# A change to a kernel

A Trainium2 kernel in raw Bass for eight cores. Each change is traced through the code before it is run; then its result is given, and at the end why.

## The inputs

From the reference program:

~~~python
kernel_name = 'mk_macaron_d1_jaxref_1024_1448ea'
def setup_inputs(seed: int = 0):
    np.random.seed(seed)
    _w = jnp.asarray
    def _L0_attn_setup():
        import jax, jax.numpy as jnp
        import numpy as np
        DIM = 1024
        DIM_HEAD = 128
        HEADS = 8
        DIM_INNER = DIM_HEAD * HEADS
        key = jax.random.key(seed)
        k_x, k_qkv, k_out = jax.random.split(key, 3)
        x = jax.random.normal(k_x, (2, 2048, DIM), dtype=jnp.float32)
        gamma = jnp.ones((DIM,), dtype=jnp.float32)
        w_qkv = jax.random.uniform(k_qkv, (DIM_INNER * 3, DIM), dtype=jnp.float32, minval=-1.0, maxval=1.0) / np.sqrt(DIM)
        w_out = jax.random.uniform(k_out, (DIM, DIM_INNER), dtype=jnp.float32, minval=-1.0, maxval=1.0) / np.sqrt(DIM_INNER)
        return {'x': x, 'gamma': gamma, 'w_qkv': w_qkv, 'w_out': w_out}
    _L0_attn_in = _L0_attn_setup()
    def _L0_ffn_setup():
        import jax, jax.numpy as jnp
        import numpy as np
        LORA_DIM = 16
        LORA_TOKEN_INDEX = 1
        B, S, D, H = (4, 2048, 1024, 4096)
        key = jax.random.key(seed)
        ks = jax.random.split(key, 6)
        x = jax.random.normal(ks[0], (B, S, D), dtype=jnp.float32)
        W1 = jax.random.normal(ks[1], (H, D), dtype=jnp.float32) * 0.02
        b1 = jnp.zeros((H,), dtype=jnp.float32)
        W2 = jax.random.normal(ks[2], (D, H), dtype=jnp.float32) * 0.02
        b2 = jnp.zeros((D,), dtype=jnp.float32)
        scale = jnp.asarray(0.001, dtype=jnp.float32)
        return {'x': x, 'W1': W1, 'b1': b1, 'W2': W2, 'b2': b2, 'scale': scale}
    _L0_ffn_in = _L0_ffn_setup()
    _d = {
        "L0_attn_x": _L0_attn_in["x"],
        "L0_attn_gamma": _L0_attn_in["gamma"],
        "L0_attn_w_qkv": _L0_attn_in["w_qkv"],
        "L0_attn_w_out": _L0_attn_in["w_out"],
        "L0_ffn_W1": _L0_ffn_in["W1"],
        "L0_ffn_b1": _L0_ffn_in["b1"],
        "L0_ffn_W2": _L0_ffn_in["W2"],
        "L0_ffn_b2": _L0_ffn_in["b2"],
        "L0_ffn_scale": _L0_ffn_in["scale"],
    }
    _x0 = _d["L0_attn_x"]
    _d["L0_attn_x"] = jax.random.normal(jax.random.fold_in(jax.random.key(seed), 1), (16, 2048, 1024), dtype=_x0.dtype)
    del _x0
    return _d
~~~

## The kernel

This version passes the check below. Parts that the changes do not touch are left out, as marked.

~~~python
import contextlib
import numpy as np
import ml_dtypes
import concourse.bass as bass
import concourse.mybir as mybir
F32 = mybir.dt.float32
BF16 = mybir.dt.bfloat16
AF = mybir.ActivationFunctionType
ALU = mybir.AluOpType
AX = mybir.AxisListType
bfnp = ml_dtypes.bfloat16
DM = 1024
S = 2048
BPC = 2
H = 4096
CC = 8
HC = 32
DH = 128
HEADS = 8
NHALF = 2
HPH = 4
SCALE_ATTN = DH ** -0.5
CUSH = 30.0
NT = 1024
LN_EPS = 1e-5
QO0, K0, V0 = 0, 5 * S, 8 * S
NSLAB = 24
SLABW = 4096
SM_B1, SM_GAM, SM_B2, SM_SCALE, SM_W = 0, HC, HC + CC, HC + 2 * CC, HC + 2 * CC + 1
def host_constants():
    c = {}
    c["ident_bf"] = np.eye(128, dtype=bfnp)
    c["mean_bf"] = np.full((128, 128), 1.0 / DM, bfnp)
    c["ones_bf"] = np.ones((128, 128), bfnp)
    c["part_bf"] = np.full((128, 128), 1.0 / 32, bfnp)
    c["mean_f32"] = np.full((128, 128), 1.0 / DM, np.float32)
    j = np.arange(128)[None, :]
    k = np.arange(128)[:, None]
    c["tri_bf"] = np.where(j >= k, 0.0, -1e30).astype(bfnp)
    cols = np.zeros((128, 6), np.float32)
    cols[:, 0] = LN_EPS
    cols[:, 1] = 1e-30
    for i in range(4):
        cols[32 * i, 2 + i] = 1.0
    c["cols_f32"] = cols
    return c
class Sig:
    def __init__(self, sem, step, known):
        self.sem, self.step, self.known = sem, step, known
        self.seen, self.n = {}, 0
    def up(self, key):
        self.n += self.step
        self.seen[key] = self.n
        return self.step
    def at(self, key):
        return self.known[key] if self.known is not None else 1
COMPUTE_SIGS = (
    "sum_mm", "sq_mm", "tr_mm", "even_mm", "h_mm", "m_mm", "proj_mm", "nrm_mm", "s_mm", "rs_mm", "pv_mm", "op_mm",
    "sq", "musq", "lnv", "rstd", "lt_ev", "odd", "gelu", "ev", "proj_ev", "nsq", "bnd_mm", "nmask", "nln", "nsqrt", "exp", "b2h",
    "add", "var", "sub", "xnd", "nmax", "nprod", "nneg", "recip", "hi", "lo", "comb", "take", "oaev", "resa", "wbt", "zero",
    "tsum", "ssum", "rad", "rap", "addp", "xnp",
)
DMA_SIGS = ("ini", "late", "xs0", "xs1", "xs2", "fl0", "fl1", "wc0", "wc1", "wc2", "last") + tuple(
    f"xl{i}" for i in range(8)) + tuple(f"st{i}" for i in range(8)) + tuple(
    f"sp{i}" for i in range(4)) + tuple(f"rl{i}" for i in range(3))
def fresh(st, seq, ti):
    return ti == 0 and not (st == "f1" and seq > 0)
def quads(st, seq, ti, p):
    if ti == 1 and p == 0:
        return [(n, nh) for nh in range(2) for n in range(3)] + [(3, 0), (3, 1)]
    if fresh(st, seq, ti) and p == 0:
        first = [(0, 0), (1, 0), (0, 1), (1, 1)]
    else:
        first = [(0, 0), (0, 1), (1, 0), (1, 1)]
    return first + [(n, nh) for n in range(2, 4) for nh in range(2)]
def next_norms(st, seq, ti):
    if ti == 0:
        return (st, seq, NT), (st, seq, NT + 512)
    if st == "f1":
        return ("at", seq, 0), ("at", seq, 512)
    if seq + 1 < BPC:
        return ("f1", seq + 1, 0), ("f1", seq + 1, 512)
    return None
AT_SLABS = [(hh, n) for hh in range(NHALF) for n in (2, 0, 1)] + [(0, 3), (1, 3)]
FEED = [(seq, st, idx) for seq in range(BPC) for st in ("f1", "f2") for idx in range(16)]
RAW_POS = (0, 1, 2, 0, 1, 0, 2, 1)
SUM_POS = {4: 2, 5: 1, 6: 0, 7: 2}
SUMS = ("S2", "S1", "S3", "S4")
PRODUCTS = ((0, "raw", 0, 0), (1, "raw", 1, 1), (0, "sum", 0, 4), (2, "sum", 1, 3),
            (0, "sum", 2, 5), (2, "sum", 3, 2), (0, "raw", 3, 6))
OUT_OF = ((0, 0), (0, 0), (0, 1), (1, 1), (1, 1), (0, 1), (1, 0))
FINAL_POS = {(0, 0): 1, (0, 1): 5, (1, 0): 6, (1, 1): 4}
NE = 6
def slot_of(st, seq, pos):
    return (pos - seq - (st == "f2")) % 3
def dram_slab(idx):
    p, n = divmod(idx, 8)
    return 2 * n + p if n < 4 else 8 + 4 * p + n - 4
def ev_no(f, ti, p, j, pos):
    return EV_NO[f, ti, p, j, pos]
EVICTED = ((0, 2, 3, 4), (0, 2, 3, 4, 6))
ON_DVE = ((1, 5, 6), (1, 5))
BIASED = (0, 2, 4, 6)
EV_KEYS = [((st, seq), ti, p, j, pos) for seq in range(BPC) for st in ("f1", "f2") for ti in range(2)
           for p in range(2) for j in range(4) for pos in EVICTED[p]]
EV_NO = {key: n for n, key in enumerate(EV_KEYS)}
AHEAD = 3
UNITS = [(h, qb) for h in range(HEADS) for qb in range(4)]
FIRST = [("v", 0, t) for t in range(8)]
# ... lines 110 to 112 left out
LATER = []
# ... lines 114 to 116 left out
HALVES = [(6, 4, 5, 5)] * 5 + [(6, 3, 4, 3), (6, 3, 3, 0), (0, 0, 6, 10)]
OPS = sum(HALVES[-1]) // 2
NORM_AFTER = (3.5, 6, 7, 7, 7, 4.5, 5, 3.5)
BOUND_AFTER = ((5.5, 7, 8.5), (10, 12, 13.5), (10.5, 12.5, 14), (10.5, 12.5, 14), (10.5, 12.5, 14), (7.5, 8.5, 9.5), (8, 9.5, 10.5),
               (6, 7.5, 8.5))
class Order:
    def __init__(self):
        self.items, self.now, self.due, self.open = [], 0.0, [], False
    def settle(self):
        later = []
        for t, item in sorted(self.due, key=lambda d: d[0]):
            held = self.open and item[0] in ("norm", "bound")
            held |= item[0] in ("bound", "root", "shift") and any(
                i[0] in ("norm", "bound", "root") and i[-1] == item[-1] for _, i in later)
            if t <= self.now and not held:
                self.items.append(item)
            else:
                later.append((t, item))
        self.due = later
    def hurry(self, ui):
        self.items += [item for t, item in self.due if item[0] in ("comb", "tail") and item[3] == ui]
        self.due = [d for d in self.due if not (d[1][0] in ("comb", "tail") and d[1][3] == ui)]
    def add(self, item, time):
        self.items.append(item)
        self.now += time
        self.settle()
    def after(self, time, item):
        self.due.append((self.now + time, item))
    def half(self, kind, h, nb, half):
        self.open = half == 0
        self.add(("op" if kind == "op" else "proj", kind, h, nb, half), 1.0)
        if half == 1 and kind in "qk":
            if h >= 2:
                self.after((6.0, 4.5, 3.0, 1.5)[nb], ("sq", kind, h, nb))
            elif nb == 3:
                for i in range(4):
                    self.after(1.5, ("sq", kind, h, i))
# ... lines 154 to 158 left out
def attn_order():
    o = Order()
    for group in FIRST:
        for half in range(2):
# ... lines 163 to 166 left out
    for ui, (h, qb) in enumerate(UNITS):
# ... lines 168 to 172 left out
        for kt in range(nkt):
            while todo and len(scored) <= AHEAD:
                u, k = todo.pop(0)
                o.add(("s",) + UNITS[u] + (k, g, u), 0.2)
                scored.append((u, k, g))
                g += 1
            u, k, gi = scored.pop(0)
            assert (u, k) == (ui, kt)
            o.add(("pv", h, qb, kt, gi, ui), 0.25)
            if kt == 1:
                o.hurry(ui - 1)
            if kt % 8 == 7 or kt == nkt - 1:
                o.add(("sum", h, qb, kt // 8, gi, ui), 0.25 * (kt % 8 + 1) / 4)
            while put < (HALVES[h][qb] * (kt + 1) + nkt - 1) // nkt:
                o.half(*(ops if h == HEADS - 1 else later).pop(0))
# ... lines 188 to 200 left out
AT_SQ_ACT = {g: ((1024, 1536)[g // 4], 2 * (g % 4)) for g in range(8)}
AT_SQ_PE = {g + 2: v for g, v in AT_SQ_ACT.items()}
AT_MEAN = {5: 1024, 9: 1536}
AT_MUSQ = {5: 1024, 9: 1536}
AT_RSTD = {6: 1024, 13: 1536}
SCHED = attn_order()
S_BANK = (0, 1, 2)
SUM_OF = {i[4]: (i[5], i[3] // 8) for i in SCHED if i[0] == "pv"}
RING = 12
LAST_G = {i[5]: i[4] for i in SCHED if i[0] == "pv"}
LAST_PROJ = [i[1:4] for i in SCHED if i[0] == "proj"][-1]
def emit(tables):
    nc = bass.Bass("TRN2", target_bir_lowering=False, dynamic_dma_scratch_size=8192)
    C = host_constants()
    xT = nc.dram_tensor("xT", [BPC, CC, 128, S], F32, kind="ExternalInput").ap()
    outT = nc.dram_tensor("outT", [BPC, CC, 128, S], F32, kind="ExternalOutput").ap()
    wall = nc.dram_tensor("wall", [NSLAB, 128, SLABW], F32, kind="ExternalInput").ap()
    smallh = nc.dram_tensor("smallh", [128, SM_W], F32, kind="ExternalInput").ap()
    kept = nc.dram_tensor("kept", [2 * BPC, 16, 128, SLABW], BF16).ap()
    consts = {k: nc.inline_tensor(v, name=k).ap() for k, v in C.items()}
    with contextlib.ExitStack() as ctx:
        def sb(name, shape, dtype):
            return ctx.enter_context(nc.sbuf_tensor(name, shape, dtype))
        R = sb("R", [128, CC * S], F32)
        arena = sb("arena", [128, HC * NT], BF16)
        xn = sb("xn", [128, CC * S], BF16)
        wb = [sb(f"wb{i}", [128, SLABW], BF16) for i in range(3)]
        tA = sb("tA", [128, 512], F32)
        tB = sb("tB", [128, 512], F32)
        rstd = sb("rstd", [128, 512], F32)
        tC = sb("tC", [128, 512], F32)
        sqt = sb("sqt", [128, 1024], BF16)
        pb = sb("pb", [128, 512 * RING], BF16)
        lt = sb("lt", [128, DM], BF16)
        oddc = [sb(f"oddc{i}", [128, 64], F32) for i in range(2)]
        small = sb("small", [128, SM_W], F32)
        b2half = sb("b2half", [128, CC], F32)
        ident = sb("ident", [128, 128], BF16)
        meanb = sb("meanb", [128, 128], BF16)
        onesb = sb("onesb", [128, 128], BF16)
        meanf = sb("meanf", [128, 128], F32)
        partb = sb("partb", [128, 128], BF16)
        tri = sb("tri", [128, 128], BF16)
        cols = sb("cols", [128, 6], F32)
        nrm = sb("nrm", [128, 2], F32)
        nrd = sb("nrd", [128, 8], F32)
        nrx = sb("nrx", [128, 4], F32)
        negm = sb("negm", [128, HEADS], F32)
        b1c = small[:, SM_B1:SM_B1 + HC]
        gamc = small[:, SM_GAM:SM_GAM + CC]
        scol = small[:, SM_SCALE:SM_SCALE + 1]
        F = [xn[:, 8192 + 4096 * i: 12288 + 4096 * i].bitcast(F32) for i in range(2)]
        nsq = [t[:, 256 * i: 256 * (i + 1)].bitcast(BF16) for t in (tC, rstd) for i in range(2)]
        hi, lo = sqt[:, 0:512], sqt[:, 512:1024]
        evt = [pb[:, 1024 * i: 1024 * (i + 1)].bitcast(F32) for i in range(4)]
        evt += [arena[:, 30720 + 1024 * i: 30720 + 1024 * (i + 1)].bitcast(F32) for i in range(2)]
        ps = [ctx.enter_context(nc.psum_tensor(f"ps{i}", [128, 512], F32)) for i in range(8)]
        p6b = ps[6][:, :].bitcast(BF16)
        g = {}
        for name in COMPUTE_SIGS:
            g[name] = Sig(ctx.enter_context(nc.semaphore(name=name)), 1, tables.get(name))
        for name in DMA_SIGS:
            g[name] = Sig(ctx.enter_context(nc.semaphore(name=name)), 16, tables.get(name))
        def rsl(cc, t0, w=512):
            return R[:, cc * S + t0: cc * S + t0 + w]
        def xsl(st, cc, n0, w=512):
            slot = (n0 // 512) if st == "at" else (n0 // 512) % 2
            c0 = slot * 4096 + cc * 512 + n0 % 512
            return xn[:, c0:c0 + w]
        def act_block(b, x, w=512):
            return arena[:, b * 4096 + x * 512: b * 4096 + x * 512 + w]
        def act_12(s, a, w=512):
            c0 = 28672 + ((s % 2) * 2 + a) * 512
            return arena[:, c0:c0 + w]
        def quarter(slot, u):
            return wb[slot][:, u * 1024:(u + 1) * 1024]
        def added(e, seq, st, oc, n0):
            pos = FINAL_POS[oc % 2, (n0 // 512) % 2]
            name = "rad" if pos in ON_DVE[1] else "rap"
            e.wait_ge(g[name].sem, g[name].at(((st, seq), n0 // NT, 1, oc // 2, pos)))
        def r_ready(e, st, seq, n0, cc):
            if st == "f1" and seq == 0:
                name = ("xs0", "xs1", "xs2", "xs2")[n0 // 512]
                e.wait_ge(g[name].sem, g[name].at(7 if name == "xs2" else 3))
            elif st == "f1":
                for c in range(CC):
                    e.wait_ge(g[f"xl{c}"].sem, g[f"xl{c}"].at((seq, n0 // NT)))
            elif st == "at":
                added(e, seq, "f1", cc, n0)
            else:
                e.wait_ge(g["resa"].sem, g["resa"].at((seq, cc, n0)))
        def on_pool(st, n0):
            return st != "at" and n0 == NT
        def normed(e, st, seq, n0, cc):
            name = "xnp" if on_pool(st, n0) else "xnd"
            e.wait_ge(g[name].sem, g[name].at((st, seq, n0, cc)))
        def qcol(h, nb):
            return (QO0 + h * S if h < 5 else V0 + (h - 5) * S) + nb * 512
        def kcol(h, t0):
            return K0 + (h % 3) * S + t0
        def vcol(hh, kt):
            return V0 + hh * 4 * S + kt * 512
        def ln_places(st, n0):
            if (st, n0) == ("at", 1536):
                return tB, tA, rstd, 6, 4
            if (st, n0) in (("f1", 0), ("f1", NT), ("at", 0), ("f2", 512), ("f2", NT)):
                return tB, tA, rstd, 6, 7
            return tC, tC, tC, 5, 7
        def ln_temps(st, n0):
            if st == "at" and n0 < 1536:
                return F[n0 // NT][:, 0:512], F[n0 // NT][:, 512:1024]
            if st == "at" or st == "f2" and n0 < NT:
                return evt[0], evt[1]
            return tB, tA
        def summed_on_dve(st, seq, n0):
            return (st, seq) == ("f1", 0) and n0 < NT or st == "at" and n0 >= NT
        def odd_at(st, seq):
            return oddc[(2 * seq + (st == "f2")) % 2]
# ... lines 319 to 334 left out
        def at_released(seq, m):
            if m >= 6:
                return "op_mm", (seq, 3, CC - 1)
            hh, n = AT_SLABS[m]
            half = [i[1:4] for i in SCHED if i[0] == "proj" and i[1] == "qkv"[n]
                    and i[2] // (1 if n == 2 else 4) == hh]
            return "proj_mm", (seq,) + half[-1]
        def stored(e, feed, n_over):
            seq, st, idx = feed
            e.wait_ge(g[f"sp{n_over % 4}"].sem, g[f"sp{n_over % 4}"].at((seq, st, n_over)))
        def attn_slab(e, seq, hh, n):
            m = AT_SLABS.index((hh, n))
            slot = slot_of("at", seq, m)
            e.wait_ge(g[f"wc{slot}"].sem, g[f"wc{slot}"].at((seq, m)))
            return wb[slot]
        def tensor_program(pe):
            freed = {}
            def bank_free(b):
                if b in freed:
                    name, key = freed[b]
                    pe.wait_ge(g[name].sem, g[name].at(key))
            def ln_mean(st, seq, n0):
                k = (st, seq, n0)
                src, _, _, b, _ = ln_places(st, n0)
                bank_free(b)
                name = "add" if summed_on_dve(st, seq, n0) else "addp"
                pe.wait_ge(g[name].sem, g[name].at((k, 6)))
                pe.matmul(ps[b][:, :], meanf[:, :], src[:, :], start=True, stop=True).then_inc(
                    g["sum_mm"].sem, g["sum_mm"].up(k))
                freed[b] = ("sub", (k, CC - 1))
            def ln_square(st, seq, n0, cc):
                k = (st, seq, n0)
                b = ln_places(st, n0)[4]
                if cc == 0:
                    bank_free(b)
                pe.wait_ge(g["sq"].sem, g["sq"].at((k, cc)))
                pr = cc % 2
                pe.matmul(ps[b][:, :], meanb[:, :], sqt[:, pr * 512:(pr + 1) * 512], start=(cc == 0),
                          stop=(cc == CC - 1)).then_inc(g["sq_mm"].sem, g["sq_mm"].up((k, cc)))
                freed[b] = ("var", k)
            def turn_tokens(st, seq):
                normed(pe, st, seq, 0, CC - 1)
                bank_free(6)
                for cc in range(CC):
                    i = pe.transpose(p6b[0:16, cc * 128:(cc + 1) * 128], xsl(st, cc, 1, 16), ident[:, :])
                i.then_inc(g["tr_mm"].sem, g["tr_mm"].up((st, seq)))
                freed[6] = ("lt_ev", (st, seq))
            def even_row(feed, half):
                seq, st, idx = feed
                p, n = divmod(idx, 8)
                pe.wait_ge(g["lt_ev"].sem, g["lt_ev"].at((st, seq)))
                bank_free(4)
                if n < 4:
                    row = lt[:, p * 512:(p + 1) * 512]
                else:
                    row = lt[:, half * 512:(half + 1) * 512].rearrange("t (o s) -> t s o", s=4)
                pe.matmul(ps[4][:, :], ident[:, 2 * n:2 * n + 1].broadcast_to([128, 128]), row, start=True,
                          stop=True).then_inc(g["even_mm"].sem, g["even_mm"].up((feed, half)))
                freed[4] = ("wbt", (feed, half if n >= 4 else 1))
            def weights(st, seq, ti, p, n, half):
                if ti == 0:
                    pe.wait_ge(g["wbt"].sem, g["wbt"].at(((seq, st, 8 * p + n), half)))
                elif half == 0:
                    rl = g[f"rl{slot_of(st, seq, RAW_POS[n])}"]
                    pe.wait_ge(rl.sem, rl.at((seq, st, 8 * p + n)))
# ... lines 400 to 470 left out
            def start():
                for cc in range(CC):
                    ln_square("f1", 0, 0, cc)
                ln_mean("f1", 0, 0)
                for cc in range(CC):
                    ln_square("f1", 0, 512, cc)
                turn_tokens("f1", 0)
                even_row((0, "f1", 0), 0)
                ln_mean("f1", 0, 512)
            def attn(seq):
                wo = {}
                def out_projection(qb, oc, b, f0, f1):
# ... lines 483 to 491 left out
                    if f1 == 2 * HPH:
                        m.then_inc(g["op_mm"].sem, g["op_mm"].up((seq, qb, oc)))
                        freed[b] = ("resa", (seq, oc, qb * 512))
                pe.wait_ge(g["late"].sem, g["late"].at("all"))
                turn, scoring, groups = 0, False, 0
                for item in SCHED:
# ... lines 498 to 501 left out
                    if what == "proj":
# ... lines 503 to 523 left out
                        if half == 1:
                            m.then_inc(g["proj_mm"].sem, g["proj_mm"].up((seq, kind, h, nb)))
                            freed[b] = ("proj_ev", (seq, kind, h, nb))
                            turn += 1
                    elif what == "op":
                        _, _, qb, oc, half = item
                        if half == 0:
                            bank_free(b)
                        out_projection(qb, oc, b, 4 * half, 4 * half + 4)
                        turn += half
                    elif what == "norm":
                        _, kind, h = item
                        bank_free(b)
# ... lines 537 to 541 left out
                        turn += 1
                    elif what == "bound":
                        h = item[1]
                        bank_free(b)
# ... lines 546 to 549 left out
                        turn += 1
                    elif what == "s":
                        _, h, qb, kt, gi, ui = item
                        if not scoring:
# ... lines 554 to 580 left out
                            g["pv_mm"].sem, g["pv_mm"].up((seq, gi)))
                        freed[ob] = ("oaev", (seq, ui))
                    elif what == "sum":
                        _, h, qb, batch, gi, ui = item
                        if batch == 0:
                            bank_free(5)
                        last = min(8 * batch + 7, 4 * qb + 3)
                        for kt in range(8 * batch, last + 1):
                            j = kt % 4
                            w0 = 128 * max(0, kt - 4 * qb)
                            p0 = ((gi - last + kt) % RING) * 512
                            if qb == 0:
                                m = pe.matmul(ps[5][:, w0:512], onesb[:, :], pb[:, p0 + w0:p0 + 512], start=(kt == 0),
                                              stop=(kt == 3))
                            else:
                                m = pe.matmul(ps[5][32 * j:32 * j + 32, w0:512], onesb[:, 0:32],
                                              pb[:, p0 + w0:p0 + 512], start=(kt < 4), stop=(kt >= 4 * qb))
                        m.then_inc(g["rs_mm"].sem, g["rs_mm"].up((seq, ui, batch)))
                        freed[5] = ("take", (seq, ui))
                    elif what == "comb":
                        _, h, qb, ui = item
                        pe.wait_ge(g["hi"].sem, g["hi"].at((seq, ui)))
# ... lines 603 to 606 left out
                for qb in range(4):
                    for oc in range(CC):
# ... lines 609 to 625 left out
                        if n == 25:
                            even_row((seq, "f2", 0), 0)
            pe.wait_ge(g["ini"].sem, g["ini"].at("all"))
            for seq in range(BPC):
                if seq == 0:
# ... lines 631 to 634 left out
        def scalar_program(act):
            held = {}
            def free(name):
                for s, k in held.get(name, ()):
                    act.wait_ge(g[s].sem, g[s].at(k))
            def ln_square(st, seq, n0, cc):
                k = (st, seq, n0)
                r_ready(act, st, seq, n0, cc)
                pr = cc % 2
                free(f"sqt{pr}")
                act.activation(sqt[:, pr * 512:(pr + 1) * 512], rsl(cc, n0), AF.Square).then_inc(
                    g["sq"].sem, g["sq"].up((k, cc)))
                held[f"sqt{pr}"] = [("sq_mm", (k, cc))]
            def ln_musq(st, seq, n0):
                k = (st, seq, n0)
                _, mus, _, b, _ = ln_places(st, n0)
                if mus is tA:
                    free("tA")
                act.wait_ge(g["sum_mm"].sem, g["sum_mm"].at(k))
                act.activation(mus[:, :], ps[b][:, :], AF.Square).then_inc(g["musq"].sem, g["musq"].up(k))
            def ln_rstd(st, seq, n0):
# ... lines 656 to 663 left out
                act.activation(dev[:, :], dev[:, :], AF.Exp, scale=-0.5).then_inc(g["rstd"].sem, g["rstd"].up(k))
                last = [("xnp" if on_pool(st, n0) else "xnd", (st, seq, n0, CC - 1))]
                if (st, n0) != ("at", NT):
                    held["tA"] = last
                    held["rstd"] = last
            def ln_squares(st, seq, n0, cc0=0, cc1=CC):
                for cc in range(cc0, cc1):
                    ln_square(st, seq, n0, cc)
            def tokens(st, seq):
                free("lt")
                act.wait_ge(g["zero"].sem, g["zero"].at(0))
                act.wait_ge(g["tr_mm"].sem, g["tr_mm"].at((st, seq)))
                act.copy(lt[0:16, :], p6b[0:16, :]).then_inc(g["lt_ev"].sem, g["lt_ev"].up((st, seq)))
                free(f"odd{(2 * seq + (st == 'f2')) % 2}")
                odd = xn[:, 0:4096].rearrange("p (c t) -> p c t", c=CC)[:, :, 2:17:2].rearrange("p c i -> p i c")
                act.mul(odd_at(st, seq)[:, :].rearrange("p (i c) -> p i c", c=CC), odd, scol).then_inc(
                    g["odd"].sem, g["odd"].up((st, seq)))
                last = (seq, st, 15)
                held["lt"] = [("even_mm", (last, 1))]
                held[f"odd{(2 * seq + (st == 'f2')) % 2}"] = [("wbt", (last, 1))]
            def front(st, seq):
                ln_squares(st, seq, 0)
                ln_musq(st, seq, 0)
                ln_rstd(st, seq, 0)
                ln_squares(st, seq, 512)
                tokens(st, seq)
                ln_musq(st, seq, 512)
                ln_rstd(st, seq, 512)
# ... lines 692 to 745 left out
            def attn(seq):
                turn, scoring, groups = 0, False, 0
                for item in SCHED:
# ... lines 749 to 755 left out
                    if what == "proj" and item[4] == 1:
# ... lines 757 to 761 left out
                        if kind == "q":
                            if h >= 5 and nb == 0:
                                act.wait_ge(g["pv_mm"].sem, g["pv_mm"].at((seq, LAST_G[15])))
                            i = act.mul(arena[:, qcol(h, nb):qcol(h, nb) + 512], ps[b][:, :], float(SCALE_ATTN))
                        elif kind == "k":
                            if h >= 3 and nb == 0:
                                act.wait_ge(g["pv_mm"].sem, g["pv_mm"].at((seq, LAST_G[4 * (h - 3) + 3])))
                            i = act.copy(arena[:, kcol(h, nb * 512):kcol(h, nb * 512) + 512], ps[b][:, :])
                        else:
# ... lines 771 to 780 left out
                        groups += 1
                    elif what == "root":
                        h = item[1]
                        act.wait_ge(g["nprod"].sem, g["nprod"].at((seq, h, 1)))
# ... lines 785 to 787 left out
                        act.activation(nrx[:, 3:4], nrx[:, 3:4], AF.Exp, scale=0.5).then_inc(
                            g["nsqrt"].sem, g["nsqrt"].up((seq, h)))
                    elif what == "s":
                        _, h, qb, kt, gi, ui = item
                        w0 = 128 * max(0, kt - 4 * qb)
# ... lines 793 to 795 left out
                        if gi >= RING:
                            act.wait_ge(g["rs_mm"].sem, g["rs_mm"].at((seq,) + SUM_OF[gi - RING]))
                        act.wait_ge(g["s_mm"].sem, g["s_mm"].at((seq, gi)))
                        act.activation(pb[:, p0 + w0:p0 + 512], ps[S_BANK[gi % 3]][:, w0:512], AF.Exp,
                                       bias=negm[:, h:h + 1]).then_inc(g["exp"].sem, g["exp"].up((seq, gi)))
                held["rstd"] = [("nrm_mm", (seq, "k", HEADS - 1))]
                held["sqt0"] = held["sqt1"] = [("comb", (seq, 31))]
                front("f2", seq)
            act.wait_ge(g["ini"].sem, g["ini"].at("all"))
            for seq in range(BPC):
                if seq == 0:
# ... lines 807 to 812 left out
        def vector_program(dve):
            held = {}
            def free(name):
                for s, k in held.get(name, ()):
                    dve.wait_ge(g[s].sem, g[s].at(k))
            def ln_add(st, seq, n0, j):
# ... lines 819 to 829 left out
                else:
                    dve.wait_ge(g["add"].sem, g["add"].at((k, j - 1)))
                    i = dve.tensor_add(t[:, :], t[:, :], rsl(j + 1, n0))
                i.then_inc(g["add"].sem, g["add"].up((k, j)))
            def ln_sum(st, seq, n0):
                for j in range(7):
                    ln_add(st, seq, n0, j)
            def ln_var(st, seq, n0):
                k = (st, seq, n0)
                dve.wait_ge(g["musq"].sem, g["musq"].at(k))
                dve.wait_ge(g["sq_mm"].sem, g["sq_mm"].at((k, CC - 1)))
                _, mus, _, _, b = ln_places(st, n0)
                dve.tensor_sub(mus[:, :], ps[b][:, :], mus[:, :]).then_inc(g["var"].sem, g["var"].up(k))
            def ln_one(st, seq, n0, cc):
                k = (st, seq, n0)
                _, _, dev, b, _ = ln_places(st, n0)
                if cc == 0:
                    dve.wait_ge(g["rstd"].sem, g["rstd"].at(k))
                    free("tB")
                    free("xn")
                t = ln_temps(st, n0)[cc % 2]
                if cc >= 2:
                    normed(dve, st, seq, n0, cc - 2)
                dve.tensor_sub(t[:, :], rsl(cc, n0), ps[b][:, :]).then_inc(g["sub"].sem, g["sub"].up((k, cc)))
                held["tB"] = [("xnp" if on_pool(st, n0) else "xnd", (st, seq, n0, CC - 1))]
                if dev is tC:
                    held["tC"] = held["tB"]
                if on_pool(st, n0):
                    return
                dve.wait_ge(g["sub"].sem, g["sub"].at((k, cc)))
                if st == "at":
                    i = dve.scalar_tensor_tensor(xsl(st, cc, n0), t[:, :], gamc[:, cc:cc + 1], dev[:, :], ALU.mult,
                                                 ALU.mult)
                else:
                    i = dve.tensor_mul(xsl(st, cc, n0), t[:, :], dev[:, :])
                i.then_inc(g["xnd"].sem, g["xnd"].up((st, seq, n0, cc)))
            def ln_apply(st, seq, n0):
                for cc in range(CC):
                    ln_one(st, seq, n0, cc)
            def make(feed, half):
                seq, st, idx = feed
                p, n = divmod(idx, 8)
                if half == 0 or n >= 4:
                    dve.wait_ge(g["even_mm"].sem, g["even_mm"].at((feed, half)))
                if half == 0:
                    dve.wait_ge(g["odd"].sem, g["odd"].at((st, seq)))
                    last = released(st, seq, 0, p, n)
                    if last is not None:
                        dve.wait_ge(g[last[0]].sem, g[last[0]].at(last[1]))
                    over = {1: 8 * p - 1, 3: 8 * p, 4: 8 * p + 1, 5: 8 * p + 3}.get(n, -1)
                    if over >= 0:
                        stored(dve, feed, over)
                dve.wait_ge(g[f"fl{half}"].sem, g[f"fl{half}"].at(feed))
                odd = odd_at(st, seq)
                wt = wb[slot_of(st, seq, RAW_POS[n])]
                for k in range(4):
                    cc = 4 * half + k if n < 4 else 4 * p + k
                    c0 = (4 * half + k) * 512
                    i = dve.scalar_tensor_tensor(wt[:, c0:c0 + 512], ps[4][:, :], odd[:, n * 8 + cc: n * 8 + cc + 1],
                                                 F[half][:, k * 512:(k + 1) * 512], ALU.mult, ALU.add)
                i.then_inc(g["wbt"].sem, g["wbt"].up((feed, half)))
            def make_slab(feed):
                make(feed, 0)
                make(feed, 1)
            def weight_sum(f, ti, p, n, what):
                st, seq = f
                raw, sums = slot_of(st, seq, RAW_POS[n]), slot_of(st, seq, SUM_POS[n])
                feed = (seq, st, 8 * p + n)
                u = SUMS.index(what)
                if what == "S1":
                    if ti == 0:
                        dve.wait_ge(g["wbt"].sem, g["wbt"].at((feed, 1)))
                        stored(dve, feed, 8 * p + (2 if n == 4 else n - 1))
                    else:
                        dve.wait_ge(g[f"rl{raw}"].sem, g[f"rl{raw}"].at((seq, st, 8 * p + n)))
                    if n == 4:
                        dve.wait_ge(g["h_mm"].sem, g["h_mm"].at((f, ti, p, 2, 1, 3)))
                if n > 4 and what == "S1":
                    dve.wait_ge(g["ssum"].sem, g["ssum"].at((f, ti, p, n - 1, "S4")))
                if n > 4 and what in ("S1", "S2", "S4"):
                    dve.wait_ge(g["m_mm"].sem, g["m_mm"].at((f, ti, p, n - 5, {"S2": 0, "S1": 1, "S4": 6}[what])))
                x, y, op = {"S1": (quarter(raw, 2), quarter(raw, 3), ALU.add),
                            "S3": (quarter(raw, 0), quarter(raw, 2), ALU.subtract),
                            "S2": (quarter(sums, 1), quarter(raw, 0), ALU.subtract),
                            "S4": (quarter(raw, 1), quarter(sums, 0), ALU.subtract)}[what]
                if what in ("S2", "S4"):
                    dve.wait_ge(g["ssum"].sem, g["ssum"].at((f, ti, p, n, "S1" if what == "S2" else "S2")))
                dve.tensor_tensor(quarter(sums, u), x, y, op).then_inc(g["ssum"].sem, g["ssum"].up((f, ti, p, n, what)))
            def weight_sums(f, ti, p, n):
                for what in ("S1", "S3", "S2"):
                    weight_sum(f, ti, p, n, what)
            def act_sums(f, ti, p, s):
                b11, b21, b22, t1, t2, t3, t4 = (act_block(b, 2 * s, 1024) for b in (0, 1, 2, 3, 4, 5, 6))
                b12 = act_12(s, 0, 1024)
                dve.wait_ge(g["gelu"].sem, g["gelu"].at((f, ti, p, s, 1, 3)))
                dve.tensor_sub(t3, b22, b12).then_inc(g["tsum"].sem, g["tsum"].up((f, ti, p, s, "T3")))
                dve.tensor_sub(t1, b12, b11).then_inc(g["tsum"].sem, g["tsum"].up((f, ti, p, s, "T1")))
                dve.wait_ge(g["tsum"].sem, g["tsum"].at((f, ti, p, s, "T3")))
                dve.tensor_add(t2, t3, b11).then_inc(g["tsum"].sem, g["tsum"].up((f, ti, p, s, "T2")))
                dve.wait_ge(g["tsum"].sem, g["tsum"].at((f, ti, p, s, "T2")))
                dve.tensor_sub(t4, b21, t2).then_inc(g["tsum"].sem, g["tsum"].up((f, ti, p, s, "T4")))
            def residual_add(f, ti, p, j, pos):
                st, seq = f
                oc, nh = 2 * j + OUT_OF[pos][0], OUT_OF[pos][1]
                r = rsl(oc, ti * NT + nh * 512)
                key = (f, ti, p, j, pos)
                if pos in (1, 5):
                    dve.wait_ge(g["rap"].sem, g["rap"].at((f, ti, p, j, {1: 0, 5: 2}[pos])))
                dve.wait_ge(g["m_mm"].sem, g["m_mm"].at(key))
                b = 3 if PRODUCTS[pos][0] == 0 and j % 2 == 1 else PRODUCTS[pos][0]
                dve.scalar_tensor_tensor(r, ps[b][:, :], 0.5, r, ALU.mult, ALU.add).then_inc(
                    g["rad"].sem, g["rad"].up(key))
            def ffn(st, seq):
                f = (st, seq)
                for ti in range(2):
                    norms = next_norms(st, seq, ti)
                    for p in range(2):
# ... lines 947 to 976 left out
                        if a and not new:
                            apply = [[(a, c) for c in range(4)], [(a, c) for c in range(4, 8)],
                                     [(b, c) for c in range(4)], [(b, c) for c in range(4, 8)]]
                        elif a:
                            apply = [[], [(a, c) for c in range(3)], [(a, c) for c in range(3, 6)],
                                     [(a, c) for c in range(6, 8)]]
# ... lines 983 to 1013 left out
            def start():
                ln_sum("f1", 0, 0)
                ln_var("f1", 0, 0)
                ln_apply("f1", 0, 0)
                ln_sum("f1", 0, 512)
                make_slab((0, "f1", 0))
            def attn(seq):
                def residual(qb, oc, b):
                    dve.wait_ge(g["op_mm"].sem, g["op_mm"].at((seq, qb, oc)))
                    dve.tensor_add(rsl(oc, qb * 512), rsl(oc, qb * 512), ps[b][:, :]).then_inc(
                        g["resa"].sem, g["resa"].up((seq, oc, qb * 512)))
# ... lines 1025 to 1035 left out
                for item in SCHED:
# ... lines 1037 to 1042 left out
                    if what == "proj":
                        turn += item[4]
                    elif what == "op" and item[4] == 1:
                        turn += 1
                        residual(item[2], item[3], b)
                    elif what == "sq":
                        _, kind, h, nb = item
                        dve.wait_ge(g["proj_ev"].sem, g["proj_ev"].at((seq, kind, h, nb)))
# ... lines 1051 to 1054 left out
                        dve.tensor_mul(nsq[nb], arena[:, c0:c0 + 512], arena[:, c0:c0 + 512]).then_inc(
                            g["nsq"].sem, g["nsq"].up((seq, kind, h, nb)))
                    elif what == "norm":
                        _, kind, h = item
                        w = "qk".index(kind)
# ... lines 1060 to 1068 left out
                        held["nrd"] = (seq, h)
                    elif what == "bound":
                        h = item[1]
                        turn += 1
# ... lines 1073 to 1076 left out
                        dve.tensor_mul(nrx[:, 2:3], nrx[:, 0:1], nrx[:, 1:2]).then_inc(
                            g["nprod"].sem, g["nprod"].up((seq, h, 1)))
                    elif what == "shift":
                        h = item[1]
                        dve.wait_ge(g["nsqrt"].sem, g["nsqrt"].at((seq, h)))
                        if seq > 0:
                            dve.wait_ge(g["exp"].sem, g["exp"].at((seq - 1, LAST_G[31])))
                        dve.tensor_scalar(negm[:, h:h + 1], nrx[:, 3:4], -1.01, float(CUSH), ALU.mult,
                                          ALU.add).then_inc(g["nneg"].sem, g["nneg"].up((seq, h)))
                    elif what == "split":
                        _, h, qb, ui = item
                        dve.wait_ge(g["rs_mm"].sem, g["rs_mm"].at((seq, ui, qb // 2)))
                        dve.tensor_copy(hi, ps[5][:, :]).then_inc(g["hi"].sem, g["hi"].up((seq, ui)))
                        dve.wait_ge(g["hi"].sem, g["hi"].at((seq, ui)))
                        dve.tensor_sub(lo, ps[5][:, :], hi).then_inc(g["lo"].sem, g["lo"].up((seq, ui)))
                    elif what == "tail":
                        _, h, qb, ui = item
                        rec = tA if ui % 2 == 0 else tB
# ... lines 1095 to 1097 left out
                        if qb == 0:
                            dve.wait_ge(g["rs_mm"].sem, g["rs_mm"].at((seq, ui, 0)))
                        else:
                            dve.wait_ge(g["comb"].sem, g["comb"].at((seq, ui)))
# ... lines 1102 to 1104 left out
                        dve.wait_ge(g["recip"].sem, g["recip"].at((seq, ui)))
                        dve.wait_ge(g["pv_mm"].sem, g["pv_mm"].at((seq, LAST_G[ui])))
                        dve.tensor_mul(arena[:, o0:o0 + 512], ps[3 + ui % 2][:, :], rec[:, :]).then_inc(
                            g["oaev"].sem, g["oaev"].up((seq, ui)))
# ... lines 1109 to 1111 left out
                for qb in range(4):
                    for oc in range(CC):
# ... lines 1114 to 1127 left out
                        if n >= 28:
                            ln_one("f2", seq, 512, n - 28)
            dve.wait_ge(g["ini"].sem, g["ini"].at("all"))
            for seq in range(BPC):
                if seq == 0:
# ... lines 1133 to 1136 left out
        def gpsimd_program(pool):
# ... lines 1138 to 1153 left out
            def ln_scale(st, seq, n0, cc):
                t = ln_temps(st, n0)[cc % 2]
                dev = ln_places(st, n0)[2]
                pool.wait_ge(g["sub"].sem, g["sub"].at(((st, seq, n0), cc)))
                pool.tensor_mul(xsl(st, cc, n0), t[:, :], dev[:, :]).then_inc(
                    g["xnp"].sem, g["xnp"].up((st, seq, n0, cc)))
            def residual_add(f, ti, p, j, pos):
                st, seq = f
                oc, nh = 2 * j + OUT_OF[pos][0], OUT_OF[pos][1]
                r = rsl(oc, ti * NT + nh * 512)
                key = (f, ti, p, j, pos)
                if pos == 4:
                    pool.wait_ge(g["rap"].sem, g["rap"].at((f, ti, p, j, 3)))
                elif p == 1:
                    name, before = {0: ("rad", 1), 2: ("rad", 5), 3: ("rap", 4), 6: ("rad", 6)}[pos]
                    pool.wait_ge(g[name].sem, g[name].at((f, ti, 0, j, before)))
                pool.wait_ge(g["ev"].sem, g["ev"].at(key))
                pool.tensor_add(r, r, evt[ev_no(*key) % NE][:, :]).then_inc(g["rap"].sem, g["rap"].up(key))
            def attn_weights(seq, m):
                slot = slot_of("at", seq, m)
                if m < 3:
                    sig, key = "m_mm", (("f1", seq), 1, 1) + ((2, 5), (3, 6), (3, 5))[m]
                else:
                    sig, key = at_released(seq, m - 3)
                pool.wait_ge(g[sig].sem, g[sig].at(key))
                ld = g[f"wc{slot}"]
                pool.dma_start(wb[slot][:, :], wall[16 + 4 * AT_SLABS[m][0] + AT_SLABS[m][1]],
                               max_dma_last_dim=4096).then_inc(ld.sem, ld.up((seq, m)))
            def store(seq, ti, oc):
                added(pool, seq, "f2", oc, ti * NT)
                added(pool, seq, "f2", oc, ti * NT + 512)
                st = g[f"st{oc}"]
                pool.dma_start(outT[seq][oc][:, ti * NT:(ti + 1) * NT], rsl(oc, ti * NT, NT)).then_inc(
                    st.sem, st.up((seq, ti)))
            def refill(seq, ti, oc):
                st, ld = g[f"st{oc}"], g[f"xl{oc}"]
                pool.wait_ge(st.sem, st.at((seq, ti)))
                pool.dma_start(rsl(oc, ti * NT, NT), xT[seq + 1][oc][:, ti * NT:(ti + 1) * NT]).then_inc(
                    ld.sem, ld.up((seq + 1, ti)))
            def ffn(st, seq):
                f = (st, seq)
                for ti in range(2):
                    norms = next_norms(st, seq, ti)
                    for p in range(2):
# ... lines 1198 to 1204 left out
                        if st == "f1" and seq > 0 and ti == 0 and p == 0:
                            pool.wait_ge(g["wbt"].sem, g["wbt"].at(((seq, "f1", 2), 1)))
                            for oc in range(CC):
                                refill(seq - 1, 1, oc)
# ... lines 1209 to 1241 left out
        def sync_program(sp):
            R3 = R[:, :].rearrange("p (cc s) -> p cc s", cc=CC)
            def x_block(blk):
                for c in range(4):
                    s = g[f"xs{blk}"]
                    sp.dma_start(R3[:, 2 * c:2 * c + 2, blk * 512:(blk + 1) * 512],
                                 xT[0][2 * c:2 * c + 2, :, blk * 512:(blk + 1) * 512].rearrange(
                                     "c p s -> p c s")).then_inc(s.sem, s.up(c))
            x_block(0)
            ini = g["ini"]
            for dst, src in ((meanb, consts["mean_bf"]), (meanf, consts["mean_f32"]), (cols, consts["cols_f32"]),
                             (ident, consts["ident_bf"]), (small, smallh)):
                sp.dma_start(dst[:, :], src).then_inc(ini.sem, ini.up("all"))
            def keep(feed):
                seq, st, idx = feed
                sp.wait_ge(g["wbt"].sem, g["wbt"].at((feed, 1)))
                sg = g[f"sp{idx % 4}"]
                slot = slot_of(st, seq, RAW_POS[idx % 8])
                sp.dma_start(kept[2 * seq + (st == "f2")][idx], wb[slot][:, :]).then_inc(sg.sem, sg.up(feed))
            def again(seq, st, idx):
                p, n = divmod(idx, 8)
                sig, key = released(st, seq, 1, p, n)
                sp.wait_ge(g[sig].sem, g[sig].at(key))
                stored(sp, (seq, st, idx), idx)
                if idx < 3:
                    over = (13, 15, 14)[idx]
                    stored(sp, (seq, st, over), over)
                slot = slot_of(st, seq, RAW_POS[n])
                ld = g[f"rl{slot}"]
                sp.dma_start(wb[slot][:, :], kept[2 * seq + (st == "f2")][idx]).then_inc(ld.sem, ld.up((seq, st, idx)))
            for k, feed in enumerate(FEED):
                seq, st, idx = feed
                if k == 1:
                    x_block(1)
                    late = g["late"]
                    for dst, src in ((onesb, consts["ones_bf"]), (partb, consts["part_bf"]), (tri, consts["tri_bf"])):
                        sp.dma_start(dst[:, :], src).then_inc(late.sem, late.up("all"))
                if 2 <= k < 2 + CC:
                    s = g["xs2"]
                    sp.dma_start(rsl(k - 2, NT, NT), xT[0][k - 2][:, NT:S]).then_inc(s.sem, s.up(k - 2))
                for half in range(2):
                    if k > 0:
                        sp.wait_ge(g["wbt"].sem, g["wbt"].at((FEED[k - 1], half)))
                    if st == "f2" and idx == 0:
                        sp.wait_ge(g["proj_mm"].sem, g["proj_mm"].at((seq,) + LAST_PROJ))
                    ld = g[f"fl{half}"]
                    sp.dma_start(F[half][:, :], wall[dram_slab(idx)][:, half * 2048:(half + 1) * 2048]).then_inc(
                        ld.sem, ld.up(feed))
                if idx > 0:
                    keep(FEED[k - 1])
                if idx == 15:
                    keep(feed)
                    for i in range(16):
                        again(seq, st, i)
            last = g["last"]
            for oc in range(CC):
                for nh in range(2):
                    n0 = NT + nh * 512
                    added(sp, BPC - 1, "f2", oc, n0)
                    sp.dma_start(outT[BPC - 1][oc][:, n0:n0 + 512], rsl(oc, n0)).then_inc(last.sem, last.up((oc, nh)))
            sp.wait_ge(last.sem, last.n)
        with nc.Block() as block:
            block.tensor(tensor_program)
            block.scalar(scalar_program)
            block.vector(vector_program)
            block.gpsimd(gpsimd_program)
            block.sync(sync_program)
        counts = {name: s.seen for name, s in g.items()}
    return nc, counts
def build():
    _, counts = emit({})
    nc, _ = emit(counts)
    return nc
def weight_slabs(w_qkv, w_out, w1, w2):
    f32 = np.float32
    out = np.empty((NSLAB, 128, SLABW), f32)
    out[0:8] = np.asarray(w1, f32).reshape(8, 512, CC, 128).transpose(0, 3, 2, 1).reshape(8, 128, SLABW)
    out[8:16] = np.asarray(w2, f32).reshape(4, 2, 128, 4, 2, 2, 2, 128).transpose(4, 0, 7, 1, 5, 6, 3, 2).reshape(8, 128, SLABW)
    qkv = np.asarray(w_qkv, f32).reshape(3, 2, 512, CC, 128).transpose(1, 0, 4, 3, 2).reshape(2, 3, 128, SLABW)
    wo = np.asarray(w_out, f32).reshape(DM, 2, 4, 128).transpose(1, 3, 2, 0).reshape(2, 128, SLABW)
    for hh in range(NHALF):
        out[16 + hh * 4:19 + hh * 4] = qkv[hh]
        out[19 + hh * 4] = wo[hh]
    return out
def shard_inputs(L0_attn_x, L0_attn_gamma, L0_attn_w_qkv, L0_attn_w_out,
                 L0_ffn_W1, L0_ffn_b1, L0_ffn_W2, L0_ffn_b2, L0_ffn_scale):
    f32 = np.float32
    com = {
        "wall": weight_slabs(L0_attn_w_qkv, L0_attn_w_out, L0_ffn_W1, L0_ffn_W2),
        "smallh": np.ascontiguousarray(np.concatenate([
            np.asarray(L0_ffn_b1, f32).reshape(HC, 128).T,
# ... lines 1333 to 1344 left out
def gather_outputs(results):
    outs = []
    for r in results:
        o = np.asarray(r["outT"]).reshape(BPC, DM, S).transpose(0, 2, 1)
        outs.append(o)
    return np.ascontiguousarray(np.concatenate(outs, axis=0))
from concourse.bass_utils import run_bass_kernel_spmd
def kernel(**inputs):
    maps = shard_inputs(**inputs)
    nc = build()
    res = run_bass_kernel_spmd(nc, maps, core_ids=list(range(8)))
    return gather_outputs(res.results)
~~~

## The check

Each version is built for the chip and then run in the instruction-level simulator with its race detector on. The run must end, and the outputs must be finite and agree with the reference within bounds. A version can fail by a data race, a semaphore race, a deadlock, NaN or inf, wrong values, a read of memory that it has not written, or a refusal by the build. The simulator fills memory that was never written with NaN and refuses most reads of bytes that still belong to an earlier tile.

## Change 1, to the kernel above

~~~diff
--- before.py
+++ after.py
@@ -60,7 +60,7 @@
     "add", "var", "sub", "xnd", "nmax", "nprod", "nneg", "recip", "hi", "lo", "comb", "take", "oaev", "resa", "wbt", "zero",
     "tsum", "ssum", "rad", "rap", "addp", "xnp",
 )
-DMA_SIGS = ("ini", "late", "xs0", "xs1", "xs2", "fl0", "fl1", "wc0", "wc1", "wc2", "last") + tuple(
+DMA_SIGS = ("ini", "late", "xs0", "xs1", "xs2", "fl0", "fl1", "fa", "wc0", "wc1", "wc2", "last") + tuple(
     f"xl{i}" for i in range(8)) + tuple(f"st{i}" for i in range(8)) + tuple(
     f"sp{i}" for i in range(4)) + tuple(f"rl{i}" for i in range(3))
 def fresh(st, seq, ti):
@@ -250,6 +250,7 @@
         gamc = small[:, SM_GAM:SM_GAM + CC]
         scol = small[:, SM_SCALE:SM_SCALE + 1]
         F = [xn[:, 8192 + 4096 * i: 12288 + 4096 * i].bitcast(F32) for i in range(2)]
+        F_ahead = pb[:, 2048:6144].bitcast(F32)
         nsq = [t[:, 256 * i: 256 * (i + 1)].bitcast(BF16) for t in (tC, rstd) for i in range(2)]
         hi, lo = sqt[:, 0:512], sqt[:, 512:1024]
         evt = [pb[:, 1024 * i: 1024 * (i + 1)].bitcast(F32) for i in range(4)]
@@ -272,6 +273,10 @@
         def act_12(s, a, w=512):
             c0 = 28672 + ((s % 2) * 2 + a) * 512
             return arena[:, c0:c0 + w]
+        def f32_half(feed, half):
+            return F_ahead if feed[1:] == ("f2", 1) and half == 0 else F[half]
+        def f32_landed(feed, half):
+            return g["fa" if feed[1:] == ("f2", 1) and half == 0 else f"fl{half}"]
         def quarter(slot, u):
             return wb[slot][:, u * 1024:(u + 1) * 1024]
         def added(e, seq, st, oc, n0):
@@ -879,14 +884,15 @@
                     over = {1: 8 * p - 1, 3: 8 * p, 4: 8 * p + 1, 5: 8 * p + 3}.get(n, -1)
                     if over >= 0:
                         stored(dve, feed, over)
-                dve.wait_ge(g[f"fl{half}"].sem, g[f"fl{half}"].at(feed))
+                landed = f32_landed(feed, half)
+                dve.wait_ge(landed.sem, landed.at(feed))
                 odd = odd_at(st, seq)
                 wt = wb[slot_of(st, seq, RAW_POS[n])]
                 for k in range(4):
                     cc = 4 * half + k if n < 4 else 4 * p + k
                     c0 = (4 * half + k) * 512
                     i = dve.scalar_tensor_tensor(wt[:, c0:c0 + 512], ps[4][:, :], odd[:, n * 8 + cc: n * 8 + cc + 1],
-                                                 F[half][:, k * 512:(k + 1) * 512], ALU.mult, ALU.add)
+                                                 f32_half(feed, half)[:, k * 512:(k + 1) * 512], ALU.mult, ALU.add)
                 i.then_inc(g["wbt"].sem, g["wbt"].up((feed, half)))
             def make_slab(feed):
                 make(feed, 0)
@@ -1280,12 +1286,16 @@
                     s = g["xs2"]
                     sp.dma_start(rsl(k - 2, NT, NT), xT[0][k - 2][:, NT:S]).then_inc(s.sem, s.up(k - 2))
                 for half in range(2):
-                    if k > 0:
-                        sp.wait_ge(g["wbt"].sem, g["wbt"].at((FEED[k - 1], half)))
+                    if (st, idx, half) == ("f2", 1, 0):
+                        sp.wait_ge(g["pv_mm"].sem, g["pv_mm"].at((seq, LAST_G[31])))
+                        sp.wait_ge(g["rs_mm"].sem, g["rs_mm"].at((seq, 31, 1)))
+                    elif k > 0:
+                        user = FEED[k - 2] if (st, idx, half) == ("f2", 2, 0) else FEED[k - 1]
+                        sp.wait_ge(g["wbt"].sem, g["wbt"].at((user, half)))
                     if st == "f2" and idx == 0:
                         sp.wait_ge(g["proj_mm"].sem, g["proj_mm"].at((seq,) + LAST_PROJ))
-                    ld = g[f"fl{half}"]
-                    sp.dma_start(F[half][:, :], wall[dram_slab(idx)][:, half * 2048:(half + 1) * 2048]).then_inc(
+                    ld = f32_landed(feed, half)
+                    sp.dma_start(f32_half(feed, half)[:, :], wall[dram_slab(idx)][:, half * 2048:(half + 1) * 2048]).then_inc(
                         ld.sem, ld.up(feed))
                 if idx > 0:
                     keep(FEED[k - 1])
~~~

### Trace

1. The hunks, in order.
 - `DMA_SIGS` gains `"fa"`, a DMA semaphore with step 16.
 - `F_ahead = pb[:, 2048:6144].bitcast(F32)` is a new view of existing SBUF: 4096 bf16 columns read as 2048 fp32 columns.
 - `f32_half` and `f32_landed` choose `F_ahead` and `fa` for feed (seq, "f2", 1) half 0. Every other feed and half keeps `F[half]` and `fl{half}`.
 - `make` waits on the chosen semaphore and reads the chosen buffer.
 - `sync_program` changes two waits. Feed f2/1 half 0 waits on `pv_mm` and `rs_mm` of unit 31 in place of `wbt` of f2/0. Feed f2/2 half 0 waits on `wbt` of `FEED[k - 2]`. The DMA takes the chosen destination and semaphore.

2. Bounds and operands. `pb` is `512 * RING` = 6144 bf16 columns, so 2048:6144 ends exactly at the end. The start is byte 4096, a multiple of 4, and the length is 8192 bytes, the same 2048 fp32 as `F[0]`. The source `wall[dram_slab(1)]` is slab 2, columns 0:2048, so the DMA shapes agree. The DVE reads `[:, k * 512:(k + 1) * 512]` for k = 0..3, up to column 2048. It is an SBUF operand over all 128 partitions, like `F[half]`. No space is added.

3. What else lives in pb 2048:6144? The exp ring has 512-column slots, so this is slots 4 to 11. `evt[i]` for i = 0..3 is pb[1024i : 1024(i+1)], so `evt[2]` and `evt[3]` (2048:4096) overlap it. `ln_temps` for f2 with n0 < NT uses `evt[0], evt[1]`, columns 0:2048, which stay clear. The `ln_one("f2", seq, 512, ...)` calls at the end of `attn` therefore do not touch the loaded slab.

4. Can the DMA overwrite probabilities still being read? The new waits are `pv_mm` at `(seq, LAST_G[31])` and `rs_mm` at `(seq, 31, 1)`. Unit 31 is head 7, qb 3, with 16 key tiles. `sum` items are added at kt 7 (batch 0) and kt 15 (batch 1), so the key (seq, 31, 1) exists. It is also the key `split` uses: `(seq, ui, qb // 2)`. The key (seq, LAST_G[31]) is the one `tail` waits on. The Trainium skill's TensorE page states that matmuls start and complete in program order, so the final counts cover every earlier pv and sum read. `assert (u, k) == (ui, kt)` keeps units in order, so unit 31 holds the last pv and sum. The exp writes come before the pv matmuls that consume them. That closes the ring's reads and writes.

5. Are the f1 readers of `evt[2]` and `evt[3]` finished? Pool reads `evt` in `residual_add` and increments `rap`. The attention norms wait through `added` on positions 1, 5, 6 and 4. DVE position 1 waits on `rap` 0, position 5 waits on `rap` 2, and Pool 4 waits on `rap` 3; 6 is itself on Pool. Every evicted position of p = 1 thus precedes a final add that the norms wait on. Pool's `rap` counts also rise in issue order, and the p = 1 adds follow those of p = 0. The norms over all four token blocks precede the last unit's pv, so the DMA is ordered after those reads.

6. Can an f2 eviction overwrite `F_ahead` before `make` reads it? The evictions of `EVICTED` follow the m products, which use slabs n = 4..7. For ti = 0, `weights` waits on `wbt` at `((seq, st, 8 * p + n), half)`. The first such wait is for f2/4, and DVE makes slabs in feed order, so that `wbt` count is above the one for (f2/1, 0). `make` increments only on its fourth instruction, and the DVE queue is strict FIFO. Pool's add waits on `ev`, which comes later still. The scalar eviction's own wait lines are left out; printed `ev`/`m_mm` names suggest nothing new, and the ordering of a bank read after its matmul predates this change. The chain DVE read, `wbt`, PE, `m_mm`, eviction holds.

7. Is F[0] still being read when f2/2 half 0 arrives? `user = FEED[k - 2]` is f2/0, the last feed whose half 0 used F[0], since f2/1 half 0 is in `F_ahead`. The wait on `wbt` (f2/0, 0) follows its four reads. f2/3 half 0 goes back to `FEED[k - 1]` = f2/2, the current reader. A middle trip such as f2/8 is unchanged, as is f1/0 of the second sequence, which waits on f2/15. F[1] keeps `FEED[k - 1]` throughout.

8. Was another guard carried by the removed wait? F lies in xn 8192:16384, the attention's slots 2 and 3. f2/0 half 0 and half 1 both wait on `proj_mm` at `LAST_PROJ`, earlier on the same SP queue, which covers f2/2 too. f2 uses only slots 0 and 1 through `(n0 // 512) % 2`. The removed `wbt` (f2/0, 0) wait protected F[0], which f2/1 half 0 no longer writes.

9. Semaphore counts. `fa` rises to 16 in the first sequence and to 32 in the second; `make` waits on exactly those through `at(feed)`. The second load waits on second-sequence attention, far after the first `fa` wait. On `fl0`, f2/0's load has been waited on by DVE before `wbt` (f2/0, 0), which gates f2/2's load. So two `fl0` loads are never in flight together, the hazard the skill's DMA page names for a shared semaphore. `fl0` simply skips f2/1 in both passes of `emit`, since producer and consumer both call `f32_landed`. `fl1` is unchanged.

10. Could SP block? At f2/1 half 0 it waits for the end of scheduled attention. That needs no later SP load: f2/0's two halves are already issued, and attention's own slabs come from Pool's `attn_weights`. Then half 1 waits on `wbt` (f2/0, 1), needing `even_row` (seq, "f2", 0), issued at n == 25. f2/2 half 0 passes at once, half 1 waits on `wbt` (f2/1, 1), whose loads are issued. `keep` of f2/0 comes after f2/1's loads, and `make` needs it first at n = 3 (`over` = 0). No cycle appears.

11. Other readers of pb: the out-projection and `comb` lines are partly left out; printed `comb` uses `hi` and `lo` in `sqt`. The omitted parts of Pool and scalar `ffn` cannot be checked.

12. Forecast: the riskiest new access is the early DMA into pb slots 4 to 11. It is closed before by `rs_mm` at `(seq, 31, 1)` with `pv_mm`, and after by the `wbt` wait in `weights`. No fault was found, so the version is expected to pass.

Verdict before the run: it passes the check (chance of passing: 90 in 100).

### Result

The version passed the check. It also gave the right result on a Trainium2 chip.

## Why change 1 passed

A near version failed with a semaphore race:

~~~text
SemaphoreRace: DVE (I-24162) waits for semaphore $155 fl0 >= 272, which can be met by SP (I-29003) (incremented it to 272) and also by SP (I-29009) (incremented it to 288): on hardware the wait may pass after either.
~~~

From that version to this one:

~~~diff
--- before.py
+++ after.py
@@ -61,5 +61,5 @@
     "tsum", "ssum", "rad", "rap", "addp", "xnp",
 )
-DMA_SIGS = ("ini", "late", "xs0", "xs1", "xs2", "fl0", "fl1", "wc0", "wc1", "wc2", "last") + tuple(
+DMA_SIGS = ("ini", "late", "xs0", "xs1", "xs2", "fl0", "fl1", "fa", "wc0", "wc1", "wc2", "last") + tuple(
     f"xl{i}" for i in range(8)) + tuple(f"st{i}" for i in range(8)) + tuple(
     f"sp{i}" for i in range(4)) + tuple(f"rl{i}" for i in range(3))
@@ -276,4 +276,6 @@
         def f32_half(feed, half):
             return F_ahead if feed[1:] == ("f2", 1) and half == 0 else F[half]
+        def f32_landed(feed, half):
+            return g["fa" if feed[1:] == ("f2", 1) and half == 0 else f"fl{half}"]
         def quarter(slot, u):
             return wb[slot][:, u * 1024:(u + 1) * 1024]
@@ -883,5 +885,6 @@
                     if over >= 0:
                         stored(dve, feed, over)
-                dve.wait_ge(g[f"fl{half}"].sem, g[f"fl{half}"].at(feed))
+                landed = f32_landed(feed, half)
+                dve.wait_ge(landed.sem, landed.at(feed))
                 odd = odd_at(st, seq)
                 wt = wb[slot_of(st, seq, RAW_POS[n])]
@@ -1292,5 +1295,5 @@
                     if st == "f2" and idx == 0:
                         sp.wait_ge(g["proj_mm"].sem, g["proj_mm"].at((seq,) + LAST_PROJ))
-                    ld = g[f"fl{half}"]
+                    ld = f32_landed(feed, half)
                     sp.dma_start(f32_half(feed, half)[:, :], wall[dram_slab(idx)][:, half * 2048:(half + 1) * 2048]).then_inc(
                         ld.sem, ld.up(feed))
~~~

The weak point is the half-0 load of f2/1. It no longer waits for `wbt` of f2/0, so it can be in flight beside f2/0's half-0 load. The data are safe. The new destination `F_ahead` is guarded by `pv_mm` at `LAST_G[31]` and `rs_mm` at `(seq, 31, 1)`, and f2/2's load into `F[0]` waits for `wbt` of `FEED[k - 2]`.

The count is kept right by `f32_landed`, which sends this one load and its wait in `make` to `fa`. The near version sent it to `fl0`. There the sixteen f1 loads bring `fl0` to 256, f2/0 to 272 and f2/1 to 288. DVE's wait for 272 could then be met by either load, which is what the message names. In this version the load that brings `fl0` to 288 is f2/2's, issued after `wbt` shows that DVE has passed its wait for 272.

The deciding rule is in the message and in the Trainium skill's DMA page: for loads that are waited for separately, one semaphore per in-flight slot, since a later DMA's early engine completions can fill an earlier one's count. In the kernel before the change, `wbt` of `FEED[k - 1]` at the same half kept `fl0` to one load in flight. This version also gave the right result on a chip; the near version on a chip: not run.

The trace in hindsight. The forecast was right. Step 9 decided it: it found that `fl0` never has two loads in flight because f2/2's load waits for `wbt` (f2/0, 0), and that `fa` carries f2/1 alone at 16 and 32. It did not say in words that f2/0 and f2/1 may overlap. Step 6 guessed about the scalar eviction's unprinted waits, and steps 5 and 11 rest partly on left-out schedule, Pool and scalar lines. The pass shows that the simulator found no race there, and the chip run gave the right result.

To carry over. When a load is moved to a spare buffer and drops its wait on the previous consumer, check its completion semaphore as well as the bytes: if the previous load on that semaphore can still be in flight and a wait counts it without the early load, the early load needs a semaphore of its own.
